# A change to a kernel

A Trainium2 kernel in raw Bass. Each change is traced through the code before it is run; then its result is given, and at the end why.

## The inputs

From the reference program:

~~~python
kernel_name = 'mk_xattn_ffn_d2_seqx_r8_8b6f01'
~~~

The reference program's inputs, by name, type and shape:

~~~text
x: float32 [4, 256, 512]
ctx_1024: float32 [4, 64, 128]
_lenS2: int32 [4]
mask_SxS2_ff0: float32 [256, 64]
L0_ffn_gate_q: int32 [1792, 512]
L0_ffn_gate_s: float32 [1792, 4]
L0_ffn_up_q: int32 [1792, 512]
L0_ffn_up_s: float32 [1792, 4]
L0_ffn_down_q: int32 [512, 1792]
L0_ffn_down_s: float32 [512, 14]
L1_xattn_L_sy: float32 [64, 64]
L1_xattn_L_gy_w: float32 [64, 128]
L1_xattn_L_gy_b: float32 [64]
L1_xattn_L_yy_w: float32 [512, 64]
L1_xattn_L_yy_b: float32 [512]
L1_xattn_L_ys: float32 [256, 512]
L1_xattn_L_ss: float32 [256, 64]
L1_xattn_L_gs_w: float32 [256, 128]
L1_xattn_L_gs_b: float32 [256]
L1_xattn_Wa_s: float32 [64, 64]
L1_xattn_Wa_h: float32 [64, 128]
L1_xattn_ba: float32 [64]
L1_xattn_conv_w: float32 [10, 1, 101]
L1_xattn_Wa_f: float32 [64, 10]
L1_xattn_va: float32 [64]
L1_ffn_gate_w: float32 [16, 512]
L1_ffn_u: float32 [896, 512]
L1_ffn_g: float32 [896, 512]
L1_ffn_d: float32 [512, 896]
~~~

## The kernel

This version passes the check below. Parts that the changes do not touch are left out, as marked.

~~~python
from contextlib import ExitStack
import numpy as np
import concourse.bass as bass
from concourse import mybir
# ... lines 5 to 10 stand in the diff
AX = mybir.AxisListType
P = 128
B, S, H = 4, 256, 512
T, D = 64, 128
NCH = 2
CL = S // NCH
KT = H // P
HEADS, HD = 32, 16
I0, IT0 = 1792, 14
NE, EI = 16, 56
I1, IT1 = NE * EI, NE * EI // P
# ... lines 22 to 36 stand in the diff
        edge = m in (0, NF // 2)
# ... lines 38 to 61 stand in the diff
        def sb(name, shape, dt=F32):
            return ctx.enter_context(nc.sbuf_tensor(name, shape, dt))
        def sem(name):
            return ctx.enter_context(nc.semaphore(name))
        x_sb = sb("x_sb", [P, NCH * B, H])
        xn = sb("xn", [P, 2, H])
        xT = sb("xT", [P, KT, B * CL])
        stats = sb("stats", [P, 2, 6])
        mv = sb("mv", [P, 2, 2])
# ... lines 71 to 73 left out
        krep = sb("krep", [P, KT, B, T])
# ... lines 75 to 77 left out
        mask_sb = sb("mask_sb", [P, NCH, T])
        smax = sb("smax", [P, 32])
        rsum = sb("rsum", [P, HEADS])
        wbig = sb("wbig", [P, 2 * KT * I0 + IT0 * H])
        sscale = sb("sscale", [P, 2, I0])
        interT = sb("interT", [P, IT0, B * CL])
        sc = interT[:, 0:4, :]
        pT = interT[:, 4:6, :]
        tanh_sb = sb("tanh_sb", [P, 2, 512])
        act_sb = sb("act_sb", [P, 2, 512])
        otmp = act_sb[:, 0, :]
        lys = sb("lys", [P, KT, 256])
        gbias = sb("gbias", [P, 2])
# ... lines 91 to 136 stand in the diff
        tc_sb = sb("tc_sb", [J, B])
        s2 = sb("s2", [J, 2, B])
        gwT = sb("gwT", [P, KT, NE])
        probs = sb("probs", [P, 2, NE])
        top8 = sb("top8", [P, 2, 8])
        idx8 = sb("idx8", [P, 2, 8], U32)
        idxf = sb("idxf", [P, 2, 2])
        small = sb("small", [P, 2, 4])
# ... lines 145 to 154 stand in the diff
        bank = [ctx.enter_context(nc.psum_tensor(f"bank{i}", [P, 512], F32)) for i in range(8)]
        nw = KT * I0
        wg = wbig[:, 0:nw].rearrange("p (k o) -> p k o", k=KT)
        wu = wbig[:, nw:2 * nw].rearrange("p (k o) -> p k o", k=KT)
        wd = wbig[:, 2 * nw:].rearrange("p (k o) -> p k o", k=IT0)
        m1 = KT * I1
        w1g = wbig[:, 0:m1].rearrange("p (k o) -> p k o", k=KT)
        w1u = wbig[:, m1:2 * m1].rearrange("p (k o) -> p k o", k=KT)
# ... lines 163 to 183 stand in the diff
            for c in range(NCH):
                sp.dma_start(x_sb[:, c * B:(c + 1) * B, :], a["x"][:, c * CL:(c + 1) * CL, :].rearrange("b p h -> p b h")).then_inc(x_in[c], 16)
                if c == 0:
                    sp.dma_start(ident[:], a["c_ident"]).then_inc(s["attn_in"], 16)
                    sp.dma_start(headsel[:], a["c_headsel"]).then_inc(s["attn_in"], 16)
                    sp.dma_start(krep[:], a["krep"]).then_inc(s["attn_in"], 16)
                    sp.dma_start(mask_sb[:], a["mask_SxS2_ff0"].rearrange("(c p) t -> p c t", p=P)).then_inc(s["attn_in"], 16)
                    sp.wait_ge(s["vbd_zero"], 1)
                    for b in range(B):
                        v = a["ctx_1024"][b].rearrange("t (g d) -> t g d", g=8)
                        for h in range(2):
                            sp.dma_start(vbd[h * T:(h + 1) * T, b, :, h * 17:h * 17 + HD], v).then_inc(s["attn_in"], 16)
            for i, (dst, src) in enumerate(((wg, a["gate_qT"]), (wu, a["up_qT"]), (wd, a["down_qT"]))):
                sp.dma_start(dst.bitcast(I32), src.rearrange("(k p) o -> p k o", p=P)).then_inc(w_in[i], 16)
            for n in range(8 + len(DPART)):
                if n >= 2:
                    sp.wait_ge(s["deq0"], n - 1)
                if n < 8:
                    src = a["gate_sT"] if n < 4 else a["up_sT"]
                    sp.dma_start(sscale[:, n % 2, :], src[n % 4:n % 4 + 1, :].partition_broadcast(P)).then_inc(w_sc[n % 2], 16)
                else:
                    i0, i1 = DPART[n - 8]
                    sp.dma_start(sscale[:, n % 2, 0:(i1 - i0) * H],
                                 a["down_sT"][i0:i1, :].rearrange("g h -> (g h)").unsqueeze(0).partition_broadcast(P)).then_inc(w_sc[n % 2], 16)
# ... lines 208 to 223 stand in the diff
                sp.dma_start(dst, src).then_inc(s["fin_in"], 16)
            sp.wait_ge(s["down_done"], 2 * B)
            for dst, src in ((w1g, a["g1T"]), (w1u, a["u1T"]), (w1d, a["d1T"])):
                sp.dma_start(dst, src.rearrange("(k p) o -> p k o", p=P)).then_inc(s["w1_in"], 16)
            for dst, src in ((expert, a["c_expert"]), (lyy[0:J, :], a["LyyT"]), (lyy[J:J + 1, :], a["byy"])):
                sp.dma_start(dst, src).then_inc(s["w1_in"], 16)
            for k in range(NCH * B):
                c, b = divmod(k, B)
                sp.wait_ge(s["x_added"], 2 * B + 2 * B * c + B + b + 1)
                sp.dma_start(out[b, c * CL:(c + 1) * CL, :], x_sb[:, k, :]).then_inc(s["out_done"], 16)
            sp.wait_ge(s["out_done"], 16 * NCH * B)
# ... lines 235 to 242 stand in the diff
            pool.wait_ge(s["pchain"], 2)
            nc.gpsimd.memset(vbd[T:P, :, :, 33:34], 1.0).then_inc(s["vbd_zero"], 1)
            def rstd_of(n):
                pool.wait_ge(s["mv_ready"], n + 1)
                nc.gpsimd.tensor_scalar(vareps[:], mv[:, n % 2, 1:2], EPS, None, ALU.add).then_inc(s["vareps_ready"], 1)
                pool.wait_ge(s["vareps_ready"], n + 1)
                nc.gpsimd.tensor_tensor(rstd[:, n % 2, :], vareps[:], minus_half[:], ALU.pow).then_inc(s["rstd_ready"], 1)
            pool.wait_ge(s["attn_in"], 16 * 12)
            for k in range(NCH * B):
                b = k % B
                rstd_of(12 * (k // B) + b)
                for kt in range(KT):
                    n = k * KT + kt
                    if n >= 2:
                        pool.wait_ge(s["score_done"], n - 1)
                    nc.gpsimd.tensor_tensor(
                        kbd[:, n % 2, :].rearrange("p (h t) -> p h t", h=8),
                        krep[:, kt, b, :].unsqueeze(1).broadcast_to([P, 8, T]),
                        headsel[:].unsqueeze(2).broadcast_to([P, 8, T]), ALU.mult).then_inc(s["kbd_ready"], 1)
# ... lines 262 to 268 stand in the diff
            nc.gpsimd.tensor_scalar(wasT[:], wasT[:], 0.5, None, ALU.mult)
# ... lines 270 to 293 stand in the diff
        def _(dve):
            chain = [0]
            def link(ins):
                chain[0] += 1
                ins.then_inc(s["chain"], 1)
                dve.wait_ge(s["chain"], chain[0])
            def layernorm(n, k):
# ... lines 301 to 303 left out
                link(nc.vector.bn_stats(stats[:, q, :], x_sb[:, k, :]))
                nc.vector.bn_aggr(mv[:, q, :], stats[:, q, :]).then_inc(s["mv_ready"], 1)
                dve.wait_ge(s["rstd_ready"], n + 1)
                nc.vector.tensor_scalar(xn[:, q, :], x_sb[:, k, :], mv[:, q, 0:1], rstd[:, q, 0:1],
                                        ALU.subtract, ALU.mult).then_inc(s["ln_ready"], 1)
            def attention(k):
                c = k // B
                for kt in range(KT):
# ... lines 312 to 320 left out
                    ins = nc.vector.tensor_reduce(sc_max, v, AX.X, ALU.max)
# ... lines 322 to 330 left out
                ins = nc.vector.tensor_tensor(x_sb[:, k, :], x_sb[:, k, :], otmp, ALU.add)
# ... lines 332 to 346 left out
            def swiglu(base, tiles, expert_weights):
                for it in range(tiles):
# ... lines 349 to 357 left out
                    else:
                        nc.vector.scalar_tensor_tensor(interT[:, it, :], act_sb[:, q, :], 0.5, bank[4 + q][:], ALU.mult, ALU.mult).then_inc(s["inter_done"], 1)
            added = [0]
            def add_residual(k, bk, ready, count):
                dve.wait_ge(ready, count)
                added[0] += 1
                nc.vector.tensor_tensor(x_sb[:, k, :], x_sb[:, k, :], bk[:], ALU.add).then_inc(s["x_added"], 1)
                dve.wait_ge(s["x_added"], added[0])
            for c in range(NCH):
                dve.wait_ge(x_in[c], 16)
# ... lines 368 to 371 left out
                    dequantise()
                for b in range(B):
                    layernorm(12 * c + 4 + b, c * B + b)
                swiglu(c * IT0, IT0, False)
# ... lines 376 to 425 stand in the diff
                    add_residual(k, bank[6 + b % 2], s["yy_done"], k + 1)
                    layernorm(24 + k, k)
                for b in range(B):
                    k = c * B + b
                    q = k % 2
                    dve.wait_ge(s["lg_done"], k + 1)
                    link(nc.vector.tensor_reduce(small[:, q, 0:1], bank[2 + q][:, 0:NE], AX.X, ALU.max, negate=True))
                    nc.vector.tensor_copy(small[:, q, 1:2], small[:, q, 0:1]).then_inc(s["lgx_ready"], 1)
                    dve.wait_ge(s["pe_exp"], k + 1)
                    link(nc.vector.max(top8[:, q, :], probs[:, q, :]))
                    nc.vector.tensor_scalar(small[:, q, 2:3], top8[:, q, 0:1], top8[:, q, 1:2], None, ALU.add)
                    link(nc.vector.max_index(idx8[:, q, :], top8[:, q, :], probs[:, q, :]))
                    link(nc.vector.reciprocal(small[:, q, 3:4], small[:, q, 2:3]))
                    link(nc.vector.tensor_copy(idxf[:, q, :], idx8[:, q, 0:2]))
                    link(nc.vector.tensor_scalar(top8[:, q, 0:2], top8[:, q, 0:2], small[:, q, 3:4], None, ALU.mult))
                    for j in range(2):
                        ins = nc.vector.tensor_scalar(wsel[:, q, j, :], iota[:], idxf[:, q, j:j + 1], top8[:, q, j:j + 1], ALU.is_equal, ALU.mult)
# ... lines 443 to 452 left out
        def _(act):
# ... lines 454 to 471 left out
            for c in range(NCH):
# ... lines 473 to 482 left out
                if c == 0:
                    act.wait_ge(s["rec_in"], 48)
                    for gp in range(2):
                        last = nc.scalar.activation(gbias[:, gp:gp + 1], gbias[:, gp:gp + 1], ACT.Copy, scale=gscale[:, gp:gp + 1])
                    last.then_inc(s["achain"], 1)
                    act.wait_ge(s["achain"], 1)
                for gp in range(2):
                    act.wait_ge(s["rec_done"], 2 * c + gp + 1)
                    nc.scalar.activation(rin[:, c * CL:(c + 1) * CL, gp * 4:gp * 4 + 4].rearrange("p l b -> p b l"),
# ... lines 492 to 511 stand in the diff
                    act.wait_ge(s["c_ready"], l + 1)
# ... lines 513 to 524 stand in the diff
                    copy_xT(24 + B * c + b, b)
                for b in range(B):
                    k = c * B + b
                    q = k % 2
                    act.wait_ge(s["lgx_ready"], k + 1)
                    nc.scalar.activation(probs[:, q, :], bank[2 + q][:, 0:NE], ACT.Exp, bias=small[:, q, 1:2]).then_inc(s["pe_exp"], 1)
                    act.wait_ge(s["wt_done"], k + 1)
                    nc.scalar.activation(wT[:, b * CL:(b + 1) * CL], bank[4 + q][0:NE, 0:CL], ACT.Copy).then_inc(s["wT_ready"], 1)
                tanh_gate(2 * IT0 + c * IT1, IT1)
        @block.tensor
        def _(pe):
            mm = nc.tensor.matmul
            def transposes(n):
# ... lines 538 to 540 left out
                for kt in range(KT):
                    last = nc.tensor.transpose(bank[n % 2][:, kt * P:(kt + 1) * P], xn[:, n % 2, kt * P:(kt + 1) * P], ident[:])
                last.then_inc(s["tr_done"], 1)
            def attention(k, n_ln):
# ... lines 545 to 552 left out
                for g in range(5):
                    if g < 4:
# ... lines 555 to 558 left out
                        for j in range(4):
                            last = nc.tensor.transpose(bank[4 + n % 2][:, j * P:(j + 1) * P], sc[:, g, j * P:(j + 1) * P], ident[:])
                        last.then_inc(s["pt_done"], 1)
                    if g >= 1:
                        n = 4 * k + g - 1
                        pe.wait_ge(s["pt_copied"], n + 1)
                        for j in range(4):
                            p = 4 * (g - 1) + j
                            last = mm(bank[6 + p // 8][:, (p % 8) * 34:(p % 8) * 34 + 34], pT[:, n % 2, j * P:(j + 1) * P],
                                      vbd[:, b, p // 2, :], start=True, stop=True)
                last.then_inc(s["av_done"], 1)
            def gate_up(base, tiles, g, u, weights):
                for it in range(tiles):
# ... lines 572 to 576 left out
                    for w, bk in ((g, bank[2 + n % 2]), (u, bank[4 + n % 2])):
                        for kt in range(KT):
                            last = mm(bk[:], w[:, kt, it * P:(it + 1) * P], xT[:, kt, :], start=(kt == 0), stop=(kt == KT - 1))
                    last.then_inc(s["gu_done"], 1)
            added = [0]
            def down(base_inter, tiles, w, base_add):
                for b in range(B):
# ... lines 584 to 587 left out
                    for it in range(tiles):
                        last = mm(bank[6 + b % 2][:], interT[:, it, b * CL:(b + 1) * CL], w[:, it, :], start=(it == 0), stop=(it == tiles - 1))
                    last.then_inc(s["down_done"], 1)
            pe.wait_ge(s["attn_in"], 16 * 12)
            for c in range(NCH):
# ... lines 593 to 605 left out
                pe.wait_ge(s["xT_ready"], 12 * c + 12)
                if c == 0:
                    pe.wait_ge(s["rec_in"], 48)
                for gp in range(2):
# ... lines 610 to 616 stand in the diff
            pe.wait_ge(s["rin_ready"], 4)
            mm(bank[0][0:KW, 0:J], convw[:], wafT[:], start=True, stop=True).then_inc(s["setup_mm"], 1)
            for h in range(2):
                mm(bank[1][h * J:(h + 1) * J, 0:P], wahT[:], ctxT[:, h, :], start=True, stop=True)
# ... lines 621 to 679 stand in the diff
                    mm(bank[6 + b % 2][:], uT[:, b, :], lyy[:], start=True, stop=True).then_inc(s["yy_done"], 1)
                for b in range(B):
                    transposes(24 + c * B + b)
                pe.wait_ge(s["xT_ready"], 24 + c * B + B)
                for b in range(B + 1):
                    k = c * B + b
                    if b < B:
                        if k >= 2:
                            pe.wait_ge(s["pe_exp"], k - 1)
                        for kt in range(KT):
                            last = mm(bank[2 + k % 2][:, 0:NE], xT[:, kt, b * CL:(b + 1) * CL], gwT[:, kt, :], start=(kt == 0), stop=(kt == KT - 1))
                        last.then_inc(s["lg_done"], 1)
                    if b >= 1:
# ... lines 693 to 696 left out
                        nc.tensor.transpose(bank[4 + k % 2][0:NE, 0:P], wsel[:, k % 2, 0, :], ident[:]).then_inc(s["wt_done"], 1)
# ... lines 698 to 700 left out
def kernel(**inputs):
    import concourse.bacc as bacc
    from concourse.bass_utils import run_bass_kernel_spmd
    i = {k: np.asarray(v) for k, v in inputs.items()}
    ctx = i["ctx_1024"]
    perm = np.concatenate([np.arange(q * J, (q + 1) * J) for q in (1, 2, 0, 3)])
    kT = ctx.reshape(B, T, 8, HD).transpose(2, 3, 0, 1)
# ... lines 708 to 714 stand in the diff
        "LysT": i["L1_xattn_L_ys"][perm].T, "LssT": i["L1_xattn_L_ss"][perm].T,
# ... lines 716 to 722 stand in the diff
        **shape_constants(),
    }
    arrays = {"d_" + k: np.ascontiguousarray(v) for k, v in arrays.items()}
    nc = bacc.Bacc("TRN2", target_bir_lowering=False, num_devices=1)
    aps = {k[2:]: nc.dram_tensor(k, v.shape, mybir.dt.from_np(v.dtype), kind="ExternalInput").ap() for k, v in arrays.items()}
    out = nc.dram_tensor("d_out", (B, S, H), F32, kind="ExternalOutput").ap()
# ... lines 729 to 731 left out
~~~

## The check

Each version is built for the chip and then run in the instruction-level simulator with its race detector on. The run must end, and the outputs must be finite and agree with the reference within bounds. A version can fail by a data race, a semaphore race, a deadlock, NaN or inf, wrong values, a read of memory that it has not written, or a refusal by the build. The simulator fills memory that was never written with NaN and refuses most reads of bytes that still belong to an earlier tile.

## Change 1, to the kernel above

~~~diff
--- before.py
+++ after.py
@@ -5,6 +5,7 @@
 ALU = mybir.AluOpType
 ACT = mybir.ActivationFunctionType
 F32 = mybir.dt.float32
+F16 = mybir.dt.float16
 BF16 = mybir.dt.bfloat16
 I32 = mybir.dt.int32
 U32 = mybir.dt.uint32
@@ -22,15 +23,15 @@
 J = 64
 KW = 101
 FCH = 10
-NF = 128
+TH = T // 2
+NF = T
 BIG = 1.0e30
 EPS = 1e-5
 def shape_constants():
-    t = np.arange(T)
-    kap = np.arange(KW) - KW // 2
-    fwd = np.zeros((2 * P, T), np.float64)
-    inv = np.zeros((2 * P, T), np.float64)
-    ker = np.zeros((2 * P, KW), np.float64)
+    t = np.arange(TH)
+    k = np.arange(KW) - KW // 2
+    fwd, inv = np.zeros((P, TH)), np.zeros((P, TH))
+    ker = np.zeros((3, P, KW))
     r = 0
     for m in range(NF // 2 + 1):
         w = 2 * np.pi * m / NF
@@ -38,24 +39,31 @@
         c = (1.0 if edge else 2.0) / NF
         cos, sin = np.cos, np.sin
         for fa, fb, fc, sign in ((cos, cos, cos, 1), (cos, sin, sin, -1), (sin, sin, cos, 1), (sin, cos, sin, 1)):
-            fwd[r], inv[r], ker[r] = fa(w * t), fb(w * t), sign * c * fc(w * kap)
+            fwd[r], inv[r] = fa(w * t), fb(w * t)
+            for d in (-1, 0, 1):
+                lag = k - TH * d
+                ker[d + 1, r] = sign * c * fc(w * lag) * (np.abs(lag) < TH)
             r += 1
             if edge:
                 break
     f32 = np.float32
-    bl = np.arange(P) // T
+    fwd4 = np.tile(fwd.T, (B, 1))
+    fwd_hi = fwd4.astype(np.float16)
+    bm = np.arange(P) // TH
+    four = np.arange(B)[:, None]
     return {
         "c_ident": np.eye(P, dtype=f32),
-        "c_fwd": np.stack([np.tile(fwd[q * P:(q + 1) * P].T, (2, 1)) for q in range(2)], 1).astype(f32),
-        "c_inv": np.stack([inv[q * P:(q + 1) * P] for q in range(2)], 1).astype(f32),
-        "c_ker": np.stack([ker[q * P:(q + 1) * P].T for q in range(2)], 1).astype(f32),
+        "c_fwd": np.stack([fwd_hi, (fwd4 - fwd_hi).astype(np.float16)], 1),
+        "c_inv": inv.astype(f32),
+        "c_ker": ker.transpose(2, 0, 1).astype(f32),
         "c_headsel": (np.arange(P)[:, None] // HD == np.arange(8)[None]).astype(f32),
         "c_expert": (np.arange(I1)[None] // EI == np.arange(NE)[:, None]).astype(f32),
         "c_iota": np.tile(np.arange(NE, dtype=f32), (P, 1)),
-        "c_tvec": np.tile(np.arange(T, dtype=f32), B)[None],
+        "c_time": np.tile(np.arange(T, dtype=f32), (B, 1)),
+        "c_time2": np.stack([np.tile(np.arange(TH), B), np.tile(np.arange(TH, T), B)]).astype(f32),
         "c_gatescale": np.stack([np.where(np.arange(P) < J, 1.0, 2.0), np.ones(P)], 1).astype(f32),
-        "c_selrow": np.stack([np.ones(P), bl == 0, bl == 1]).astype(f32),
-        "c_offdiag": np.stack([np.tile(np.repeat([0, 1], T), 2), np.tile(np.repeat([1, 0], T), 2)]).astype(f32) * (2 * BIG),
+        "c_batchsel": (bm[None] == four).astype(f32),
+        "c_half_batch": np.concatenate([np.repeat(np.eye(2), B, 1), np.tile(-2 * BIG * (np.arange(B)[None] != four), (1, 2))]).astype(f32),
     }
 def build(nc, a, out):
     with ExitStack() as ctx:
@@ -91,46 +99,59 @@
         gscale = sb("gscale", [P, 2])
         rin = sb("rin", [P, S, 8])
         ident = sb("ident", [P, P])
+        identb = sb("identb", [P, P], BF16)
         ctxT = sb("ctxT", [P, 2, P])
         wahT = sb("wahT", [P, J])
         ba2 = sb("ba2", [P, 1])
         lgsT = sb("lgsT", [P, 256])
         lgyT = sb("lgyT", [P, J])
         lssT = sb("lssT", [J, 256])
+        lss3 = sb("lss3", [J, 3, 256], BF16)
         lsyT = sb("lsyT", [J, J])
-        wasT = sb("wasT", [J, 2, P])
+        wasT = sb("wasT", [J, P])
         convw = sb("convw", [FCH, KW])
         wafT = sb("wafT", [FCH, J])
         va2 = sb("va2", [P, 1])
-        vab = sb("vab", [P, 2, P])
-        fwd = sb("fwd", [P, 2, P])
-        inv = sb("inv", [P, 2, T])
-        ker = sb("ker", [KW, 2, P])
+        vah = sb("vah", [P, 2, TH], BF16)
+        vae = sb("vae", [P, 2, B])
+        fwd = sb("fwd", [P, 2, P], F16)
+        inv = sb("inv", [P, TH])
+        ker = sb("ker", [KW, 3, P])
         u_sb = sb("u_sb", [KW, J])
-        uh = sb("uh", [P, 2, J])
+        uh = sb("uh", [P, 2, P])
         enc = sb("enc", [P, P])
+        enc3 = sb("enc3", [P, 3, P], BF16)
         hg = sb("hg", [P, 2, 256])
+        hg3 = interT[:, 7:9, :].rearrange("p a n -> p (a n)").bitcast(BF16)[:, 0:1536].rearrange("p (j h g) -> p j h g", j=3, h=2)
         hy = sb("hy", [P, 2, J])
-        ones = sb("ones", [P, P])
-        tvec = sb("tvec", [1, B * T])
-        leni = sb("leni", [1, B], I32)
-        lenf = sb("lenf", [1, B])
-        selrow_f = sb("selrow_f", [3, P])
-        maskrhs_f = sb("maskrhs_f", [3, B * T])
-        selrow = sb("selrow", [3, P], BF16)
-        maskrhs = sb("maskrhs", [3, B * T], BF16)
-        onehot = sb("onehot", [1, 2, 2], BF16)
+        onesb = sb("onesb", [P, P], BF16)
+        lens = sb("lens", [B, 1], I32)
+        lens2 = sb("lens2", [2, B], I32)
+        lensf = sb("lensf", [B, 1])
+        lens2f = sb("lens2f", [2, B])
+        time = sb("time", [B, T])
+        time2 = sb("time2", [2, P])
+        bsel_f = sb("bsel_f", [B, P])
+        etl_f = sb("etl_f", [2 + B, P])
+        etr_f = sb("etr_f", [2 + B, 8])
+        bsel = sb("bsel", [B, P], BF16)
+        maskb = sb("maskb", [B, T], BF16)
+        etl = sb("etl", [2 + B, P], BF16)
+        etr = sb("etr", [2 + B, 8], BF16)
         bgy = sb("bgy", [J, 1])
-        th = sb("th", [P, P])
-        mx = sb("mx", [P, B])
-        arg = sb("arg", [P, B])
-        ex = sb("ex", [P, 2, B])
+        th = interT[:, 6, 0:P]
+        nmx = sb("nmx", [P, 1])
+        eh = sb("eh", [P, 8], F16)
+        el = sb("el", [P, 8], F16)
+        ex = sb("ex", [P, 2, 8])
         rinv = sb("rinv", [P, 2, B])
         g1 = sb("g1", [P, 8])
         gat = sb("gat", [P, 8])
         rs = sb("rs", [P, 8])
         ahn = sb("ahn", [P, 8])
-        qv = krep[:, 0:2, :, :]
+        sh = sb("sh", [J, B], F16)
+        sl = sb("sl", [J, B], F16)
+        qv = krep[:, 0, :, :].rearrange("p b t -> p (b t)").rearrange("p (i b t) -> p i b t", i=2, b=B)
         tfi = sb("tfi", [J, 8])
         xs = sb("xs", [J, 2, 12])
         ab = sb("ab", [J, 8])
@@ -145,10 +166,9 @@
         wsel = sb("wsel", [P, 2, 2, NE])
         iota = sb("iota", [P, NE])
         reuse = sscale[:].rearrange("p a b -> p (a b)")
-        ahist = reuse[:, 0:S * B].rearrange("p (l b) -> p l b", b=B)
-        shist = reuse[0:J, S * B:2 * S * B].rearrange("p (l b) -> p l b", b=B)
-        uT = reuse[0:J + 1, 2 * S * B:2 * S * B + B * CL].rearrange("p (b l) -> p b l", b=B)
-        wT = reuse[0:NE, 2 * S * B + B * CL:2 * S * B + 2 * B * CL]
+        ahist = reuse[:, 0:S * 8].rearrange("p (l b) -> p l b", b=8)
+        shist = reuse[0:J, S * 8:S * 12].rearrange("p (l b) -> p l b", b=B)
+        uT = reuse[0:J + 1, S * 12:S * 12 + B * CL].rearrange("p (b l) -> p b l", b=B)
         ahist2 = ahist.rearrange("p (i two) b -> p i two b", two=2)
         shist2 = shist.rearrange("p (i two) b -> p i two b", two=2)
         rin2 = rin[:].rearrange("p (i two) b -> p i two b", two=2)
@@ -163,21 +183,23 @@
         w1d = wbig[:, 2 * m1:2 * m1 + IT1 * H].rearrange("p (k o) -> p k o", k=IT1)
         lyy = wbig[0:J + 1, 3 * m1 + I1:3 * m1 + I1 + H]
         expert = wbig[0:NE, 3 * m1:3 * m1 + I1]
-        names = """frame_zero vareps_ready mv_ready rstd_ready x_in attn_in w0_in sc_in rec_in setup_in w1_in fin_in out_done
+        wT = wbig[0:NE, 3 * m1 + I1 + H:3 * m1 + I1 + H + B * CL]
+        names = """vareps_ready mv_ready rstd_ready x_in attn_in w0_in sc_in rec_in setup_in w1_in fin_in out_done
             gdeq_in ln_ready tr_done xT_ready chain pchain achain
             kbd_ready score_done score_read sub_done exp_done pt_done pt_copied av_done attn_done
             deq0 deq1 gu_done th_done inter_done down_done x_added
             rec_done rin_ready
             vbd_zero setup_v setup_mm setup_ps setup_cp setup_a mask_ready scale_ready
-            pre_done th_s eb_done et_done mx_read arg_ready ex_ready sum_done hg_done ah_done ahn_ready
-            qd_ready qp_ready sp_done rs_done g_ready tg_ready c_ready tc_ready s_ready rinv_ready hist_done
+            pre_done th_s eb_done et_done mx_ready eh_ready ex_ready el_ready ah_done hg_done rinv_ready ahn_ready
+            prod_ready g_ready q_ready tg_ready ab_ready c_ready tc_ready s_ready sh_ready sl_ready sp_done
+            hist_done part_ready
             y_done u_ready yy_done lg_done lgx_ready pe_exp wsel_ready wt_done wT_ready""".split()
         s = {n: sem("s_" + n) for n in names}
         w_sc = [sem(f"s_scl{i}") for i in range(2)]
         w_in = [sem(f"s_w{i}") for i in range(3)]
         x_in = [sem(f"s_x{i}") for i in range(2)]
         block = ctx.enter_context(nc.Block())
-        NSC = 9
+        SETUP = 25
         DPART = [(0, 3), (3, 6), (6, 9), (9, 12), (12, 14)]
         @block.sync
         def _(sp):
@@ -208,16 +230,17 @@
             sp.dma_start(lys[:], a["LysT"].rearrange("(k p) o -> p k o", p=P)).then_inc(s["rec_in"], 16)
             sp.dma_start(gbias[:], a["gsb2"]).then_inc(s["rec_in"], 16)
             sp.dma_start(gscale[:], a["c_gatescale"]).then_inc(s["rec_in"], 16)
-            sp.wait_ge(s["frame_zero"], 1)
             small_loads = [(ctxT[:], a["ctxT"]), (wahT[:], a["WahT"]), (lgsT[:], a["LgsT"]), (lgyT[:], a["LgyT"]),
-                           (lssT[:], a["LssT"]), (lsyT[:], a["LsyT"]), (wasT[:, 0, 0:J], a["WasT"]), (wasT[:, 1, J:P], a["WasT"]), (convw[:], a["convw"]),
+                           (lssT[:], a["LssT"]), (lsyT[:], a["LsyT"]), (convw[:], a["convw"]),
                            (wafT[:], a["WafT"]), (fwd[:], a["c_fwd"]), (inv[:], a["c_inv"]), (ker[:], a["c_ker"]),
-                           (tvec[:], a["c_tvec"]), (leni[:], a["lens"]), (selrow_f[:], a["c_selrow"]),
-                           (maskrhs_f[1:3, :], a["c_offdiag"])]
+                           (lens[:], a["lens"]), (time[:], a["c_time"]), (time2[:], a["c_time2"]),
+                           (bsel_f[:], a["c_batchsel"]), (etl_f[2:2 + B, :], a["c_batchsel"]), (etr_f[:], a["c_half_batch"])]
             for h in range(2):
                 small_loads.append((ba2[h * J:(h + 1) * J, :], a["ba"]))
                 small_loads.append((va2[h * J:(h + 1) * J, :], a["va"]))
-            assert len(small_loads) == 21
+                small_loads.append((wasT[:, h * J:(h + 1) * J], a["WasT"]))
+                small_loads.append((lens2[h:h + 1, :], a["lens"].rearrange("b o -> o b")))
+            assert len(small_loads) == SETUP
             for dst, src in small_loads:
                 sp.dma_start(dst, src).then_inc(s["setup_in"], 16)
             for dst, src in ((bgy[:], a["bgy"]), (gwT[:], a["gwT"].rearrange("(k p) e -> p k e", p=P)), (iota[:], a["c_iota"])):
@@ -235,8 +258,7 @@
         @block.gpsimd
         def _(pool):
             nc.gpsimd.memset(vbd[:], 0.0).then_inc(s["pchain"], 1)
-            nc.gpsimd.memset(wasT[:], 0.0).then_inc(s["frame_zero"], 1)
-            nc.gpsimd.memset(ones[:], 1.0)
+            nc.gpsimd.memset(onesb[:], 1.0)
             nc.gpsimd.memset(minus_half[:], -0.5)
             pool.wait_ge(s["pchain"], 1)
             nc.gpsimd.memset(vbd[0:T, :, :, 16:17], 1.0).then_inc(s["pchain"], 1)
@@ -262,7 +284,7 @@
                 if b == B - 1:
                     for j in range(B, 3 * B):
                         rstd_of(12 * (k // B) + j)
-            pool.wait_ge(s["setup_in"], 16 * 21)
+            pool.wait_ge(s["setup_in"], 16 * SETUP)
             nc.gpsimd.tensor_scalar(lssT[:, 0:J], lssT[:, 0:J], 0.5, None, ALU.mult)
             nc.gpsimd.tensor_scalar(lssT[:, 2 * J:4 * J], lssT[:, 2 * J:4 * J], 0.5, None, ALU.mult)
             nc.gpsimd.tensor_scalar(lsyT[:], lsyT[:], 0.5, None, ALU.mult)
@@ -270,24 +292,30 @@
             nc.gpsimd.tensor_scalar(lgsT[:, J:2 * J], lgsT[:, J:2 * J], 2.0, None, ALU.mult).then_inc(s["scale_ready"], 1)
             nc.gpsimd.memset(xs[:], 0.0)
             nc.gpsimd.memset(s2[:], 0.0).then_inc(s["s_ready"], 1)
-            nc.gpsimd.memset(vab[:], 0.0).then_inc(s["pchain"], 1)
+            nc.gpsimd.memset(sh[:], 0.0)
+            nc.gpsimd.memset(sl[:], 0.0).then_inc(s["sl_ready"], 1)
+            nc.gpsimd.memset(vah[:], 0.0)
+            nc.gpsimd.memset(vae[:], 0.0).then_inc(s["pchain"], 1)
             pool.wait_ge(s["deq0"], 8 + len(DPART))
             pool.wait_ge(s["pchain"], 3)
             nc.gpsimd.memset(uT[J:J + 1, :, :], 1.0).then_inc(s["pchain"], 1)
             pool.wait_ge(s["pchain"], 4)
-            nc.gpsimd.tensor_copy(vab[0:J, 0, :], va2[0:J, 0:1].broadcast_to([J, P])).then_inc(s["pchain"], 1)
+            nc.gpsimd.tensor_copy(vah[0:J, 0, :], va2[0:J, 0:1].broadcast_to([J, TH]))
+            nc.gpsimd.tensor_copy(vae[0:J, 0, :], va2[0:J, 0:1].broadcast_to([J, B])).then_inc(s["pchain"], 1)
             pool.wait_ge(s["pchain"], 5)
-            nc.gpsimd.tensor_copy(vab[J:P, 1, :], va2[J:P, 0:1].broadcast_to([J, P])).then_inc(s["setup_v"], 1)
+            nc.gpsimd.tensor_copy(vah[J:P, 1, :], va2[J:P, 0:1].broadcast_to([J, TH]))
+            nc.gpsimd.tensor_copy(vae[J:P, 1, :], va2[J:P, 0:1].broadcast_to([J, B])).then_inc(s["setup_v"], 1)
             pool.wait_ge(s["setup_v"], 1)
+            nc.gpsimd.tensor_copy(identb[:], ident[:]).then_inc(s["hist_done"], 4)
             with pool.Fori(0, S // 2) as i:
                 for par in range(2):
                     l = i * 2 + par
                     pool.wait_ge(s["s_ready"], l + 1)
                     nc.gpsimd.tensor_copy(shist2[:, bass.ds(i, 1), par, :], s2[:, par:par + 1, :]).then_inc(s["hist_done"], 1)
-                    pool.wait_ge(s["ahn_ready"], l + 1)
-                    nc.gpsimd.tensor_tensor(qv[:, 1, :, :], inv[:, 1, :].unsqueeze(1).broadcast_to([P, B, T]),
-                                            ahn[:, 4:8].unsqueeze(2).broadcast_to([P, B, T]), ALU.mult).then_inc(s["qp_ready"], 1)
-                    nc.gpsimd.tensor_tensor(ahist2[:, bass.ds(i, 1), par, :], ex[:, par:par + 1, :], rinv[:, par:par + 1, :], ALU.mult).then_inc(s["hist_done"], 1)
+                    pool.wait_ge(s["rinv_ready"], l + 1)
+                    nc.gpsimd.tensor_tensor(ahist2[:, bass.ds(i, 1), par, :].rearrange("p one (o b) -> p (one o) b", o=2),
+                                            ex[:, par, :].rearrange("p (o b) -> p o b", o=2),
+                                            rinv[:, par:par + 1, :].broadcast_to([P, 2, B]), ALU.mult).then_inc(s["hist_done"], 1)
             for n in range(6 * B, 8 * B):
                 rstd_of(n)
         @block.vector
@@ -376,50 +404,61 @@
                 for b in range(B):
                     add_residual(c * B + b, bank[6 + b % 2], s["down_done"], c * B + b + 1)
                     layernorm(12 * c + 8 + b, c * B + b)
-            dve.wait_ge(s["setup_in"], 16 * 21)
-            link(nc.vector.tensor_copy(lenf[:], leni[:]))
-            link(nc.vector.tensor_tensor(tvec[:].rearrange("p (b t) -> p b t", b=B), tvec[:].rearrange("p (b t) -> p b t", b=B),
-                                         lenf[:].unsqueeze(2).broadcast_to([1, B, T]), ALU.is_ge))
-            link(nc.vector.tensor_scalar(maskrhs_f[0:1, :], tvec[:], -BIG, None, ALU.mult))
-            nc.vector.tensor_copy(selrow[:], selrow_f[:])
-            nc.vector.tensor_copy(maskrhs[:], maskrhs_f[:])
-            link(nc.vector.memset(onehot[:], 0.0))
-            link(nc.vector.memset(onehot[:, 0, 0:1], 1.0))
-            nc.vector.memset(onehot[:, 1, 1:2], 1.0).then_inc(s["mask_ready"], 1)
+            dve.wait_ge(s["setup_in"], 16 * SETUP)
+            nc.vector.tensor_copy(lensf[:], lens[:])
+            link(nc.vector.tensor_copy(lens2f[:], lens2[:]))
+            nc.vector.tensor_scalar(maskb[:], time[:], lensf[:, 0:1], -BIG, ALU.is_ge, ALU.mult)
+            link(nc.vector.tensor_tensor(time2[:].rearrange("p (b t) -> p b t", b=B), time2[:].rearrange("p (b t) -> p b t", b=B),
+                                         lens2f[:].unsqueeze(2).broadcast_to([2, B, TH]), ALU.is_ge))
+            link(nc.vector.tensor_scalar(etl_f[0:2, :], time2[:], -BIG, None, ALU.mult))
+            nc.vector.tensor_copy(etl[:], etl_f[:])
+            nc.vector.tensor_copy(etr[:], etr_f[:])
+            nc.vector.tensor_copy(bsel[:], bsel_f[:]).then_inc(s["mask_ready"], 1)
+            def in_parts(dst, src):
+                for j in range(3):
+                    link(nc.vector.tensor_copy(dst[:, j], src))
+                    if j < 2:
+                        link(nc.vector.tensor_tensor(src, src, dst[:, j], ALU.subtract))
+            dve.wait_ge(s["scale_ready"], 1)
+            in_parts(lss3[:], lssT[:])
+            dve.wait_ge(s["setup_cp"], 2)
+            in_parts(enc3[:], enc[:])
+            in_parts(hg3, hg[:])
+            nc.vector.tensor_copy(mv[0:1, 0, 0:1], mv[0:1, 0, 1:2]).then_inc(s["part_ready"], 1)
+            def by_half(ap):
+                return ap.rearrange("p (o b) -> p o b", o=2)
             with dve.Fori(0, S // 2) as i:
                 for par in range(2):
                     l = i * 2 + par
+                    norm = rinv[:, par:par + 1, :].broadcast_to([P, 2, B])
                     dve.wait_ge(s["sp_done"], l + 1)
-                    nc.vector.tensor_tensor(rs[:].unsqueeze(1), bank[6][:, 0:8].unsqueeze(1), rin2[:, bass.ds(i, 1), par, :], ALU.add).then_inc(s["rs_done"], 1)
+                    nc.vector.tensor_tensor(rs[:].unsqueeze(1), bank[6][:, 0:8].unsqueeze(1), rin2[:, bass.ds(i, 1), par, :], ALU.add)
                     dve.wait_ge(s["eb_done"], l + 1)
-                    nc.vector.tensor_reduce(mx[:], bank[2][:, 0:256].rearrange("p (b t) -> p b t", b=B), AX.X, ALU.max).then_inc(s["mx_read"], 1)
-                    dve.wait_ge(s["et_done"], l + 1)
-                    dve.wait_ge(s["mx_read"], l + 1)
-                    nc.vector.tensor_tensor(arg[:].rearrange("p (h l) -> p h l", h=2), bank[3][:, 0:2].unsqueeze(2).broadcast_to([P, 2, 2]),
-                                            mx[:].rearrange("p (h l) -> p h l", h=2), ALU.subtract).then_inc(s["arg_ready"], 1)
-                    dve.wait_ge(s["sum_done"], l + 1)
-                    nc.vector.reciprocal(rinv[:, par, :], bank[3][:, 4:8]).then_inc(s["rinv_ready"], 1)
+                    nc.vector.tensor_reduce(nmx[:], bank[2][:, 0:T], AX.X, ALU.max, negate=True).then_inc(s["mx_ready"], 1)
+                    dve.wait_ge(s["ex_ready"], l + 1)
+                    nc.vector.tensor_tensor(el[:], ex[:, par, :], eh[:], ALU.subtract).then_inc(s["el_ready"], 1)
+                    dve.wait_ge(s["ah_done"], l + 1)
+                    nc.vector.reciprocal(rinv[:, par, :], bank[5][:, 8:12]).then_inc(s["rinv_ready"], 1)
+                    dve.wait_ge(s["rinv_ready"], l + 1)
+                    nc.vector.tensor_tensor(by_half(ahn[:]), by_half(bank[5][:, 0:8]), norm, ALU.mult).then_inc(s["ahn_ready"], 1)
                     dve.wait_ge(s["hg_done"], l + 1)
-                    dve.wait_ge(s["rinv_ready"], l + 1)
-                    nc.vector.tensor_tensor(g1[:].rearrange("p (g b) -> p g b", g=2), bank[4][:, 0:8].rearrange("p (g b) -> p g b", g=2),
-                                            rinv[:, par:par + 1, :].broadcast_to([P, 2, B]), ALU.mult).then_inc(s["chain"], 1)
-                    dve.wait_ge(s["chain"], 3 * l + (chain[0] + 1))
+                    nc.vector.tensor_tensor(by_half(g1[:]), by_half(bank[4][:, 0:8]), norm, ALU.mult).then_inc(s["prod_ready"], 1)
+                    dve.wait_ge(s["prod_ready"], l + 1)
                     nc.vector.tensor_tensor(gat[:], g1[:], rs[:], ALU.add).then_inc(s["g_ready"], 1)
-                    dve.wait_ge(s["ah_done"], l + 1)
-                    nc.vector.tensor_tensor(ahn[:].rearrange("p (g b) -> p g b", g=2), bank[5][:, 0:8].rearrange("p (g b) -> p g b", g=2),
-                                            rinv[:, par:par + 1, :].broadcast_to([P, 2, B]), ALU.mult).then_inc(s["ahn_ready"], 1)
                     dve.wait_ge(s["ahn_ready"], l + 1)
-                    nc.vector.tensor_tensor(qv[:, 0, :, :], inv[:, 0, :].unsqueeze(1).broadcast_to([P, B, T]),
-                                            ahn[:, 0:4].unsqueeze(2).broadcast_to([P, B, T]), ALU.mult).then_inc(s["qd_ready"], 1)
+                    nc.vector.tensor_tensor(qv.rearrange("p i b t -> p (i b) t"), inv[:].unsqueeze(1).broadcast_to([P, 8, TH]),
+                                            ahn[:].unsqueeze(2).broadcast_to([P, 8, TH]), ALU.mult).then_inc(s["q_ready"], 1)
                     dve.wait_ge(s["tg_ready"], l + 1)
-                    nc.vector.scalar_tensor_tensor(ab[:], tfi[:], 1.0, xs[:, par, 0:8], ALU.add, ALU.mult).then_inc(s["chain"], 1)
-                    dve.wait_ge(s["chain"], 3 * l + (chain[0] + 2))
+                    nc.vector.scalar_tensor_tensor(ab[:], tfi[:], 1.0, xs[:, par, 0:8], ALU.add, ALU.mult).then_inc(s["ab_ready"], 1)
+                    dve.wait_ge(s["ab_ready"], l + 1)
                     nc.vector.scalar_tensor_tensor(xs[:, 1 - par, 0:4], ab[:, 0:4], 0.5, ab[:, 4:8], ALU.mult, ALU.add).then_inc(s["c_ready"], 1)
+                    dve.wait_ge(s["hist_done"], 2 * l + 4)
                     dve.wait_ge(s["tc_ready"], l + 1)
                     nc.vector.scalar_tensor_tensor(s2[:, 1 - par, :], xs[:, par, 8:12], 1.0, tc_sb[:], ALU.add, ALU.mult).then_inc(s["s_ready"], 1)
-                    nc.vector.tensor_copy(mv[0:1, 0, 0:1], mv[0:1, 0, 1:2]).then_inc(s["chain"], 1)
-            chain[0] += 3 * S
-            dve.wait_ge(s["chain"], chain[0])
+                    dve.wait_ge(s["s_ready"], l + 2)
+                    nc.vector.tensor_copy(sh[:], s2[:, 1 - par, :]).then_inc(s["sh_ready"], 1)
+                    dve.wait_ge(s["sh_ready"], l + 1)
+                    nc.vector.tensor_tensor(sl[:], s2[:, 1 - par, :], sh[:], ALU.subtract).then_inc(s["sl_ready"], 1)
             for c in range(NCH):
                 for b in range(B):
                     k = c * B + b
@@ -492,20 +531,22 @@
                                          bank[4 + gp][:].rearrange("p (b l) -> p b l", b=B), ACT.Identity,
                                          bias=gbias[:, gp:gp + 1], scale=gscale[:, gp:gp + 1]).then_inc(s["rin_ready"], 1)
             act.wait_ge(s["setup_mm"], 1)
-            act.wait_ge(s["setup_in"], 336)
+            act.wait_ge(s["setup_in"], 16 * SETUP)
             nc.scalar.activation(u_sb[:], bank[0][0:KW, 0:J], ACT.Copy).then_inc(s["setup_cp"], 1)
             act.wait_ge(s["setup_mm"], 2)
             nc.scalar.activation(enc[:], bank[1][:, 0:P], ACT.Identity, bias=ba2[:, 0:1])
             nc.scalar.activation(hg[:], bank[2][:].rearrange("p (h g) -> p h g", h=2), ACT.Copy)
             nc.scalar.activation(hy[:], bank[3][:, 0:P].rearrange("p (h g) -> p h g", h=2), ACT.Copy)
-            nc.scalar.activation(uh[:], bank[4][:, 0:P].rearrange("p (h g) -> p h g", h=2), ACT.Copy).then_inc(s["setup_cp"], 1)
+            nc.scalar.activation(uh[:], bank[4][:, 0:256].rearrange("p (h g) -> p h g", h=2), ACT.Copy).then_inc(s["setup_cp"], 1)
             with act.Fori(0, S // 2) as i:
                 for par in range(2):
                     l = i * 2 + par
                     act.wait_ge(s["pre_done"], l + 1)
-                    nc.scalar.activation(th[:], bank[par][:, 0:P], ACT.Tanh).then_inc(s["th_s"], 1)
-                    act.wait_ge(s["arg_ready"], l + 1)
-                    nc.scalar.activation(ex[:, par, :], arg[:], ACT.Exp).then_inc(s["ex_ready"], 1)
+                    nc.scalar.activation(th, bank[par][:, 0:P], ACT.Tanh).then_inc(s["th_s"], 1)
+                    act.wait_ge(s["et_done"], l + 1)
+                    act.wait_ge(s["mx_ready"], l + 1)
+                    nc.scalar.activation(eh[:], bank[3][:, 0:8], ACT.Exp, bias=nmx[:, 0:1]).then_inc(s["eh_ready"], 1)
+                    nc.scalar.activation(ex[:, par, :], bank[3][:, 0:8], ACT.Exp, bias=nmx[:, 0:1]).then_inc(s["ex_ready"], 1)
                     act.wait_ge(s["g_ready"], l + 1)
                     nc.scalar.activation(xs[:, par, 4:12], gat[J:P, :], ACT.Tanh, scale=0.5)
                     nc.scalar.activation(tfi[:], gat[0:J, :], ACT.Tanh, scale=0.5).then_inc(s["tg_ready"], 1)
@@ -513,12 +554,11 @@
                     nc.scalar.activation(tc_sb[:], xs[:, 1 - par, 0:4], ACT.Tanh, scale=0.5).then_inc(s["tc_ready"], 1)
             act.wait_ge(s["fin_in"], 48)
             for c in range(NCH):
-                for h in range(2):
-                    act.wait_ge(s["y_done"], 2 * c + h + 1)
-                    if h == 0 and c > 0:
-                        act.wait_ge(s["yy_done"], B * c)
-                    nc.scalar.activation(uT[0:J, 2 * h:2 * h + 2, :], bank[4 + h][0:J, 0:256].rearrange("p (l b) -> p b l", b=2),
-                                         ACT.Tanh, bias=bgy[:, 0:1]).then_inc(s["u_ready"], 1)
+                act.wait_ge(s["y_done"], c + 1)
+                if c > 0:
+                    act.wait_ge(s["yy_done"], B * c)
+                nc.scalar.activation(uT[0:J, :, :], bank[4][0:J, :].rearrange("p (l b) -> p b l", b=B),
+                                     ACT.Tanh, bias=bgy[:, 0:1]).then_inc(s["u_ready"], 1)
                 for b in range(B):
                     if c > 0 and b == 0:
                         act.wait_ge(s["gu_done"], 2 * IT0 + c * IT1)
@@ -610,7 +650,7 @@
                     for kt in range(KT):
                         last = mm(bank[4 + gp][:], lys[:, kt, gp * P:(gp + 1) * P], xT[:, kt, :], start=(kt == 0), stop=(kt == KT - 1))
                     last.then_inc(s["rec_done"], 1)
-            pe.wait_ge(s["setup_in"], 336)
+            pe.wait_ge(s["setup_in"], 16 * SETUP)
             pe.wait_ge(s["scale_ready"], 1)
             pe.wait_ge(s["setup_v"], 1)
             pe.wait_ge(s["mask_ready"], 1)
@@ -621,59 +661,72 @@
                 mm(bank[2][:, h * 256:(h + 1) * 256], ctxT[:, h, :], lgsT[:], start=True, stop=True)
                 mm(bank[3][:, h * J:(h + 1) * J], ctxT[:, h, :], lgyT[:], start=True, stop=True)
             pe.wait_ge(s["setup_cp"], 1)
-            for h in range(2):
-                last = mm(bank[4][:, h * J:(h + 1) * J], ker[:, h, :], u_sb[:], start=True, stop=True)
+            for hi in range(2):
+                for ho in range(2):
+                    last = mm(bank[4][:, hi * P + ho * J:hi * P + ho * J + J], ker[:, hi - ho + 1, :], u_sb[:], start=True, stop=True)
             last.then_inc(s["setup_mm"], 1)
-            pe.wait_ge(s["setup_cp"], 2)
+            pe.wait_ge(s["part_ready"], 1)
+            pe.wait_ge(s["hist_done"], 4)
             def masks():
-                mm(bank[2][:, 0:256], selrow[:], maskrhs[:], start=True, stop=False, skip_group_check=True)
-                for h in range(2):
-                    mm(bank[3][:, 0:2], maskrhs[0:1, h * P:(h + 1) * P], onehot[:, h, :], start=(h == 0), stop=False, skip_group_check=True)
+                mm(bank[2][:, 0:T], bsel[:], maskb[:], start=True, stop=False, skip_group_check=True)
+                mm(bank[3][:, 0:8], etl[:], etr[:], start=True, stop=False, skip_group_check=True)
+            def context_part(par):
+                for j in range(3):
+                    mm(bank[par][:, 0:P], identb[:], enc3[:, j, :], start=(j == 0), stop=False, skip_group_check=True)
             masks()
-            mm(bank[0][:, 0:P], ident[:], enc[:], start=True, stop=False, skip_group_check=True)
+            context_part(0)
             with pe.Fori(0, S // 2) as i:
                 for par in range(2):
                     l = i * 2 + par
-                    st = s2[:, par, :]
                     pe.wait_ge(s["s_ready"], l + 1)
+                    mm(bank[par][:, 0:P], wasT[:], s2[:, par, :].unsqueeze(2).broadcast_to([J, B, TH]),
+                       start=False, stop=True, skip_group_check=True).then_inc(s["pre_done"], 1)
+                    pe.wait_ge(s["sl_ready"], l + 1)
+                    for gp in range(2):
+                        for j, st in ((0, sh), (1, sh), (2, sh), (0, sl), (1, sl)):
+                            last = mm(bank[6][:, 4 * gp:4 * gp + 4], lss3[:, j, gp * P:(gp + 1) * P], st[:],
+                                      start=(j == 0 and st is sh), stop=(j == 1 and st is sl))
+                    last.then_inc(s["sp_done"], 1)
+                    context_part(1 - par)
+                    pe.wait_ge(s["th_s"], l + 1)
+                    thb = th.bitcast(BF16).rearrange("p (n two) -> p n two", two=2)
+                    for b in range(B):
+                        for h in range(2):
+                            last = mm(bank[2][b * TH:(b + 1) * TH, h * TH:(h + 1) * TH], vah[:, h, :], thb[:, b * TH:(b + 1) * TH, 1],
+                                      start=False, stop=True, skip_group_check=True)
+                    last.then_inc(s["eb_done"], 1)
+                    mm(bank[3][:, 0:8], th, vae[:], start=False, stop=True, skip_group_check=True).then_inc(s["et_done"], 1)
+                    pe.wait_ge(s["eh_ready"], l + 1)
+                    def gates(parts, e, first, final):
+                        for gp in range(2):
+                            for j in parts:
+                                for h in range(2):
+                                    ins = mm(bank[4][:, 4 * gp:4 * gp + 4], hg3[:, j, h, gp * P:(gp + 1) * P], e[:, 4 * h:4 * h + 4],
+                                             start=(first and gp == 0 and j == 0 and h == 0), stop=final, skip_group_check=True)
+                        return ins
+                    gates((0, 1, 2), eh, True, False)
+                    for j in range(2):
+                        mm(bank[5][:, 0:8], fwd[:, j, :], eh[:], start=(j == 0), stop=False, skip_group_check=True)
                     for h in range(2):
-                        last = mm(bank[par][:, 0:P], wasT[:, h, :], st[:, 2 * h:2 * h + 2].unsqueeze(2).broadcast_to([J, 2, T]),
-                                  start=False, stop=True, skip_group_check=True)
-                    last.then_inc(s["pre_done"], 1)
-                    for gp in range(2):
-                        last = mm(bank[6][:, 4 * gp:4 * gp + 4], lssT[:, gp * P:(gp + 1) * P], st, start=True, stop=True)
-                    last.then_inc(s["sp_done"], 1)
-                    mm(bank[1 - par][:, 0:P], ident[:], enc[:], start=True, stop=False, skip_group_check=True)
-                    pe.wait_ge(s["th_s"], l + 1)
+                        mm(bank[5][:, 8:12], onesb[:], eh[:, 4 * h:4 * h + 4], start=False, stop=False, skip_group_check=True)
+                    pe.wait_ge(s["el_ready"], l + 1)
+                    mm(bank[5][:, 0:8], fwd[:, 0, :], el[:], start=False, stop=True, skip_group_check=True)
                     for h in range(2):
-                        last = mm(bank[2][:, h * P:(h + 1) * P], vab[:, h, :], th[:], start=False, stop=True, skip_group_check=True)
-                    last.then_inc(s["eb_done"], 1)
-                    mm(bank[3][:, 0:2], th[:], vab[:, :, 0:1].rearrange("p h o -> p (h o)"), start=False, stop=True, skip_group_check=True).then_inc(s["et_done"], 1)
-                    pe.wait_ge(s["ex_ready"], l + 1)
-                    e_ap = ex[:, par, :]
-                    mm(bank[3][:, 4:8], ones[:], e_ap, start=True, stop=True).then_inc(s["sum_done"], 1)
-                    for gp in range(2):
-                        for h in range(2):
-                            last = mm(bank[4][:, gp * 4 + 2 * h:gp * 4 + 2 * h + 2], hg[:, h, gp * P:(gp + 1) * P], ex[:, par, 2 * h:2 * h + 2], start=True, stop=True)
-                    last.then_inc(s["hg_done"], 1)
-                    for q in range(2):
-                        last = mm(bank[5][:, 4 * q:4 * q + 4], fwd[:, q, :], e_ap, start=True, stop=True)
+                        last = mm(bank[5][:, 8:12], onesb[:], el[:, 4 * h:4 * h + 4], start=False, stop=True, skip_group_check=True)
                     last.then_inc(s["ah_done"], 1)
-                    pe.wait_ge(s["rinv_ready"], l + 1)
+                    gates((0, 1), el, False, True).then_inc(s["hg_done"], 1)
                     masks()
-                    pe.wait_ge(s["qd_ready"], l + 1)
-                    pe.wait_ge(s["qp_ready"], l + 1)
-                    for q in range(2):
-                        for h in range(2):
-                            mm(bank[1 - par][h * J:(h + 1) * J, 0:P], uh[:, q, :], qv[:, q, 2 * h:2 * h + 2, :], start=False, stop=False, skip_group_check=True)
-            pe.wait_ge(s["hist_done"], 2 * S)
+                    pe.wait_ge(s["q_ready"], l + 1)
+                    for h in range(2):
+                        mm(bank[1 - par][:, 0:P], uh[:, h, :], qv[:, h, :, :], start=False, stop=False, skip_group_check=True)
+            pe.wait_ge(s["hist_done"], 2 * S + 4)
             pe.wait_ge(s["fin_in"], 48)
             pe.wait_ge(s["w1_in"], 96)
             for c in range(NCH):
                 for h in range(2):
-                    mm(bank[4 + h][0:J, 0:256], hy[:, h, :], ahist[:, c * CL:(c + 1) * CL, 2 * h:2 * h + 2], start=True, stop=False)
-                    mm(bank[4 + h][0:J, 0:256], lsyT[:], shist[:, c * CL:(c + 1) * CL, 2 * h:2 * h + 2], start=False, stop=True).then_inc(s["y_done"], 1)
-                pe.wait_ge(s["u_ready"], 2 * c + 2)
+                    mm(bank[4][0:J, :], hy[:, h, :], ahist[:, c * CL:(c + 1) * CL, 4 * h:4 * h + 4], start=(h == 0), stop=False)
+                mm(bank[4][0:J, :], lsyT[:], shist[:, c * CL:(c + 1) * CL, :], start=False, stop=True).then_inc(s["y_done"], 1)
+                pe.wait_ge(s["u_ready"], c + 1)
                 for b in range(B):
                     k = c * B + b
                     pe.wait_ge(s["x_added"], 2 * B + 2 * B * c + max(b - 1, 0))
@@ -708,7 +761,7 @@
     krep = np.repeat(kT[:, None], 4, 1).reshape(KT, P, B, T).transpose(1, 0, 2, 3)
     arrays = {
         "x": i["x"], "ctx_1024": ctx, "mask_SxS2_ff0": i["mask_SxS2_ff0"], "krep": krep,
-        "lens": i["_lenS2"].reshape(1, B),
+        "lens": i["_lenS2"].reshape(B, 1),
         "gate_qT": i["L0_ffn_gate_q"].T, "gate_sT": i["L0_ffn_gate_s"].T,
         "up_qT": i["L0_ffn_up_q"].T, "up_sT": i["L0_ffn_up_s"].T,
         "down_qT": i["L0_ffn_down_q"].T, "down_sT": i["L0_ffn_down_s"].T,
@@ -716,7 +769,7 @@
         "LgsT": i["L1_xattn_L_gs_w"][perm].T, "gsb2": i["L1_xattn_L_gs_b"][perm].reshape(2, P).T,
         "LgyT": i["L1_xattn_L_gy_w"].T, "LsyT": i["L1_xattn_L_sy"].T, "bgy": i["L1_xattn_L_gy_b"].reshape(J, 1),
         "LyyT": i["L1_xattn_L_yy_w"].T, "byy": i["L1_xattn_L_yy_b"].reshape(1, H),
-        "ctxT": ctx.reshape(2, P, D).transpose(2, 0, 1),
+        "ctxT": ctx.reshape(B, 2, TH, D).transpose(3, 1, 0, 2).reshape(D, 2, P),
         "WahT": i["L1_xattn_Wa_h"].T, "WasT": i["L1_xattn_Wa_s"].T, "WafT": i["L1_xattn_Wa_f"].T,
         "convw": i["L1_xattn_conv_w"].reshape(FCH, KW), "ba": i["L1_xattn_ba"].reshape(J, 1), "va": i["L1_xattn_va"].reshape(J, 1),
         "gwT": i["L1_ffn_gate_w"].T, "g1T": i["L1_ffn_g"].T, "u1T": i["L1_ffn_u"].T, "d1T": i["L1_ffn_d"].T,
~~~

### Trace

1. Hunks in order.
 - F16 and constants: `TH`=32, `NF`=64, tables fwd/inv/ker for 32-step halves, new masks.
 - Buffers: `identb`, `lss3`, `enc3`, `vah`, `vae`, `eh`, `el`, `sh`, `sl`, masks; `th` and `hg3` now lie in `interT`, `qv` in `krep[:, 0]`, `wT` in `wbig`.
 - Semaphore names, `SETUP` = 25; `frame_zero` removed.
 - SP loads; Pool memsets, `hist_done` +4, shorter loop body.
 - DVE masks, `in_parts`, new loop; ACT `eh`/`ex`, single y tanh.
 - PE setup, loop and y projection; host layouts of lens and ctxT.

2. Load count. The list has ctxT, wahT, lgsT, lgyT, lssT, lsyT, convw (7), wafT, fwd, inv, ker (11), lens, time, time2 (14), bsel_f, etl_f, etr_f (17), plus 4 per h, which gives 25. All waits use `16 * SETUP`. The old `frame_zero` wait protected a memset of `wasT`. Both are gone, and the two DMAs fill all 128 columns.

3. Tables. m=0 and m=32 give one row each, and 31 others give four, so 126 rows fit in 128. The four products expand cos(w(s'-t'-lag)), and `lag = k - TH * d` with d = hi-ho matches `ker[:, hi - ho + 1, :]`. |s'-t'| ≤ 31 and |lag| ≤ 31 differ by at most 62, below period 64, so nothing aliases. `ker.transpose(2, 0, 1)` is (101,3,128), as allocated. `c_half_batch` is (6,8), matching `etr_f`.

4. Aliases. `hg3` needs 3·2·256 = 1536 bf16 of the 2048 in interT rows 7-8; `th` is in row 6. Is interT still live? DVE passes `down_done` up to 8 in `add_residual` before `in_parts`, so PE has finished reading. `reuse`: 2048 + 1024 + 512 = 3584, exactly sscale. `wT`: m1 = 3584, start 10752+896+512 = 12160, end 12672 < 21504, past expert and lyy. `qv` takes 256 fp32, exactly `krep[:, 0]`.

5. Space. Removed or shrunk arrays (wasT, vab, fwd, inv, ker, uh, th, ones, tvec, selrow and maskrhs pairs) held about 9472 bytes per partition. Their replacements with identb, lss3 and enc3 hold about 9120, plus roughly 150 of small tiles. The footprint does not grow.

6. Pool chain. `pchain` goes 1, 2, 3 (vae memset), 4 (uT), 5 (first vae copy), then `setup_v`. Waits 3, 4, 5 match. `then_inc(s["hist_done"], 4)` on a compute copy: the Trainium skill names increments of 1 for compute semaphores. Does that refuse 4? The printed rule does not show a builder check, so this stays a small risk. Numerically, PE's wait for 4 can be met only by this copy.

7. Masks. `lensf` is written just before the linked `lens2f`; the link completes after it on the strict FIFO DVE. `etl` is copied after the linked `etl_f[0:2]`, and rows 2:6 came by DMA. `mask_ready` is on the last copy. Bank 3 gets -BIG for padded time and -2·BIG for another batch's row; exp of these is 0, finite.

8. Parts. `in_parts(lss3[:], lssT[:])` follows `scale_ready`, and enc/hg follow `setup_cp` 2. Each copy and subtraction is linked. `part_ready` is later, and PE waits for it and for `hist_done` 4, so `uh` and `identb` are ready.

9. PE accumulation flags. masks() starts banks 2 and 3 over all four quadrants, so the 32-row score matmuls at partitions 0, 32, 64, 96 add. The skill's TensorE page lists all four starts as legal column tiles. Bank 4: start only at gp=0, j=0, h=0; gp=1's first write finds bits clear and overwrites, later ones add. Bank 5: start clears the bank; columns 8:12 overwrite at h=0, add at h=1, then `el` adds. Bank 6: gp=1's start clears gp=0's bits after gp=0 is complete, leaving its data.

10. Trip l=0. The wasT product lands in bank 0 over `context_part(0)`; `sl_ready` 1 from Pool covers the zeroed `sh`, `sl`. Then `context_part(1)`, `th_s` 1, scores. `thb[..., 1]` is the high half of each fp32, a truncation affecting only the subtracted maximum. That shift cancels in the normalisation. `nmx` is [P,1], equal over a batch's 32 rows. ACT waits for `et_done` and `mx_ready`. `el` waits for `ex_ready`, PE for `el_ready`, so bank 3 is fully read before masks() rewrites it. Bank 2's read ended before `mx_ready`.

11. Loop-carried reuse. Pool copies `s2[:, par]` and writes ahist, 2 increments a trip from base 4. DVE at l waits for 2l+4, so Pool has finished trip l-1 before `s2[:, 1 - par]` is overwritten; at l=0 this is 4, the identb copy. ACT rewrites `ex[:, par]` at l+2, after DVE's wait of 2(l+1)+4 at l+1, which covers Pool's trip l; likewise `rinv`. At l=255 the wait is 514, reachable since Pool's trip 254 completes it. The final PE wait is 516 = 2·256+4.

12. `sh` is rewritten after `sp_done` l+1, so PE has read it. `s_ready` l+2 counts Pool's 1 plus l+1 from DVE. `rs` has no increment now, yet DVE later waits for its own `rinv_ready`, which completes after it in FIFO. `chain` is untouched in the loop, so dropping `chain[0] += 3 * S` keeps link() counts right. A middle trip, l=100: bank 1 gets context at trip 100, qv products, then wasT at 101; its last tanh read was `th_s` 100. `qv` is rewritten only after the next trip's PE signals.

13. Types. bf16 weights with fp16 `eh`/`sh` mix two 16-bit formats; the Trainium skill does not say that they must match. fp32 pairs remain fp32. The ahist view merges a size-1 dimension in `(one o)`, harmless for addresses. Split sums hi plus lo keep about 22 bits.

14. y phase. Bank 4 [0:64, 512] takes N=512, one bank; h=0 starts, shist stops; `y_done` c+1 and `u_ready` c+1 match one increment each. ACT at c=1 waits for `yy_done` 4 before rewriting `uT`.

15. Weighing. No certain fault appears. The remaining doubts are the builder's view of the increment of 4, mixed 16-bit operands and the partition-96 output. The riskiest new access is Pool's lagging read of `ex`, `rinv` and `s2`, closed by `dve.wait_ge(s["hist_done"], 2 * l + 4)`. The forecast is a pass.

Verdict before the run: it passes the check (chance of passing: 77 in 100).

### Result

The version passed the check.

## Why change 1 passed

A near version failed with a data race:

~~~text
RaceCondition: Single-core race (core 0)
READ(identb) without proper synchronization with prior op WRITE(identb) which is Pool instruction #107, but this READ is only synchronized with Pool instructions through #106.
Prior Instruction I-339 :  PL TensorCopy out=[dt.bfloat16@identb_set:[[128, 128], [1, 128]]] in=[dt.float32@ident_set:[[128, 128], [1, 128]]]  update:S[s_hist_done]+=4
Current Instruction I-2944 :  PE Matmult out=[dt.float32@bank0_set:[[512, 128], [1, 128]]] in=[dt.bfloat16@enc3_set:[[384, 128], [1, 128]], dt.bfloat16@identb_set:[[128, 128], [1, 128]]] start_tensor_calc=True stop_tensor_calc=False tile_size=(128, 128) tile_position=(0, 0) 
~~~

From that version to this one:

~~~diff
--- before.py
+++ after.py
@@ -667,4 +667,5 @@
             last.then_inc(s["setup_mm"], 1)
             pe.wait_ge(s["part_ready"], 1)
+            pe.wait_ge(s["hist_done"], 4)
             def masks():
                 mm(bank[2][:, 0:T], bsel[:], maskb[:], start=True, stop=False, skip_group_check=True)
~~~

The place that the near version breaks is the new `identb`. Pool writes it with `nc.gpsimd.tensor_copy(identb[:], ident[:])`, issued after the copy that increments `setup_v`. PE reads it in `context_part(0)`, before its loop. The wait `pe.wait_ge(s["setup_v"], 1)` covers Pool only through the last `vae` copy, and `part_ready` comes from DVE, which does not wait for the `identb` copy before it.

The near version lacked only `pe.wait_ge(s["hist_done"], 4)`. Its message pairs Pool I-339, the TensorCopy into `identb` with `update:S[s_hist_done]+=4`, with PE I-2944, the Matmult into bank0 from `enc3` and `identb`. It places the write at Pool instruction #107 and says the read is synchronised only through #106. That one is likely the last `vae` copy, which carries `setup_v`.

The added wait needs the copy's own increment. The only other one Pool can reach before PE starts its loop is the single `+1` of the first `shist2` copy, because the `ahist2` product waits for `rinv_ready`, which depends on PE. A total of 4 therefore implies that `identb` has landed.

The deciding rule comes from the message and agrees with the Trainium skill's architecture page: engines run independently and synchronise only through semaphores.

The trace in hindsight. The forecast was right. Step 8 decided it, naming PE's waits on `part_ready` and on `hist_done` 4 as what makes `identb` ready; step 6 added that only the copy's increment can meet that 4. Neither said that `setup_v` stops one Pool copy short, and step 15 ranked Pool's reads of `ex`, `rinv` and `s2` as riskier.

Step 5 is false in "Removed or shrunk arrays (wasT, vab, fwd, inv, ker, uh": `ker` grew from 1024 to 1536 bytes per partition and `uh` from 512 to 1024. Its sum and its conclusion of no growth still hold.

For this check, the result settles the open doubts: the compute increment of 4, bf16 weights with fp16 operands, and score outputs starting at partition 96 are accepted.

To carry over. When a change adds an on-chip copy that another engine reads, check that the reader waits on an increment carried by that copy or by something ordered after it; a wait on the same engine's preceding instruction does not cover it.
